# A change to a kernel

A Trainium2 kernel in Tile. Each change is traced through the code before it is run; then its result is given, and at the end why.

## The inputs

From the reference program:

~~~python
kernel_name = 'mk_seq_preln_d1_jaxref_r4_64e654'
~~~

The reference program's inputs, by name, type and shape:

~~~text
L0_attn_X: float32 [8, 2048, 256]
L0_attn_W_Q: float32 [256, 256]
L0_attn_W_K: float32 [256, 256]
L0_attn_W_V: float32 [256, 256]
L0_ffn_w_gate: float32 [704, 256]
L0_ffn_w_up: float32 [704, 256]
L0_ffn_w_down: float32 [256, 704]
~~~

## The kernel

This version passes the check below.

~~~python
from contextlib import ExitStack
import concourse.bass as bass
import concourse.tile as tile
from concourse import mybir
from concourse._compat import with_exitstack
from concourse.bass import ts
from concourse.masks import make_identity
F32 = mybir.dt.float32
BF16 = mybir.dt.bfloat16
AF = mybir.ActivationFunctionType
ALU = mybir.AluOpType
AX = mybir.AxisListType
P = 128
GROUP = 512
BPG = GROUP // P
BAND = 8
QBLK = 16
EPS = 1e-5
SIXTH = 1.0 / 6.0
@with_exitstack
def preln_xpos_retention_fp4_ffn_kernel(
    ctx: ExitStack,
    tc: tile.TileContext,
    x: bass.AP,
    w_q: bass.AP,
    w_k: bass.AP,
    w_v: bass.AP,
    w_gate: bass.AP,
    w_up: bass.AP,
    w_down: bass.AP,
    rope: bass.AP,
    decay: bass.AP,
    out: bass.AP,
):
    nc = tc.nc
    B, L, H = x.shape
    F = w_gate.shape[0]
    HC = H // P
    NB = L // P
    NG = L // GROUP
    FH = F // 2
    FC = -(-F // P)
    WR = 88
    WC = F // WR
    cpool = ctx.enter_context(tc.tile_pool(name="consts", bufs=1))
    act_p = ctx.enter_context(tc.tile_pool(name="acts", bufs=4))
    prob_p = ctx.enter_context(tc.tile_pool(name="probs", bufs=2))
    ffn_p = ctx.enter_context(tc.tile_pool(name="ffn", bufs=2))
    small = ctx.enter_context(tc.tile_pool(name="small", bufs=4))
    ps_s = ctx.enter_context(tc.tile_pool(name="ps_s", bufs=2, space=bass.MemoryType.PSUM))
    ps_t = ctx.enter_context(tc.tile_pool(name="ps_t", bufs=2, space=bass.MemoryType.PSUM))
    ps_m = ctx.enter_context(tc.tile_pool(name="ps_m", bufs=2, space=bass.MemoryType.PSUM))
    x_tiles = {}
    def load_x(b, g):
        if b >= B:
            return
        t = act_p.tile([P, BPG, H], F32, tag="x", bufs=5, name=f"x_{b}_{g}")
        nc.sync.dma_start(
            t, x[b, g * GROUP : (g + 1) * GROUP, :].rearrange("(c p) d -> p c d", p=P)
        )
        x_tiles[b, g] = t
    load_x(0, 0)
    ident = cpool.tile([P, P], F32, name="ident")
    make_identity(nc, ident)
    neg_half = cpool.tile([P, BPG], F32, name="neg_half")
    nc.gpsimd.memset(neg_half, -0.5)
    w_pair = {}
    for name, src in (("q", w_q), ("k", w_k)):
        raw = prob_p.tile([P, L], F32, tag="p", name=f"w{name}_raw")[:, : HC * H]
        raw = raw.rearrange("p (c d) -> p c d", c=HC)
        nc.sync.dma_start(raw, src.rearrange("(c p) d -> p c d", p=P))
        t = cpool.tile([P, HC, 2, H // 2], F32, name=f"w{name}_pair")
        for half in range(2):
            nc.vector.tensor_copy(t[:, :, half, :], raw[:, :, half::2])
        w_pair[name] = t
    wv_sb = cpool.tile([P, HC, H], F32, name="wv_sb")
    nc.sync.dma_start(wv_sb, w_v.rearrange("(c p) d -> p c d", p=P))
    rope_sb = cpool.tile([P, 4, L], F32, name="rope_sb")
    for g in range(NG):
        nc.sync.dma_start(
            rope_sb[:, :, ts(g, GROUP)],
            rope[:, :, g * GROUP : (g + 1) * GROUP].rearrange("t p l -> p t l"),
        )
        if g + 1 < NG:
            load_x(0, g + 1)
    decay_sb = cpool.tile([P, 2 * BAND + 1, P], F32, name="decay_sb")
    nc.sync.dma_start(decay_sb, decay)
    wg_t = cpool.tile([P, HC, F], F32, name="wg_t")
    wu_t = cpool.tile([P, HC, F], F32, name="wu_t")
    wd_t = cpool.tile([P, FC, H], F32, name="wd_t")
    def layernorm_scale(mv, n, name):
        r = small.tile([P, BPG], F32, tag="rstd", name=f"rstd_{name}")
        nc.vector.tensor_scalar(r[:, :n], mv[:, :n, 1], EPS, None, ALU.add)
        nc.gpsimd.tensor_tensor(r[:, :n], r[:, :n], neg_half[:, :n], ALU.pow)
        return r
    def fp4(t, rows, n, name):
        nb = n // QBLK
        v = t[:rows, :n]
        v3 = v.rearrange("p (k e) -> p k e", e=QBLK)
        amax = small.tile([P, F // QBLK], F32, tag="amax", bufs=2, name=f"amax_{name}")[:rows, :nb]
        y = small.tile([P, F // QBLK], F32, tag="sixth", bufs=2, name=f"sixth_{name}")[:rows, :nb]
        res = small.tile([P, F // QBLK], F32, tag="res", bufs=2, name=f"res_{name}")[:rows, :nb]
        scale = small.tile([P, F // QBLK], F32, tag="scale", name=f"scale_{name}")[:rows, :nb]
        inv = small.tile([P, F // QBLK], F32, tag="inv", bufs=2, name=f"inv_{name}")[:rows, :nb]
        nc.vector.tensor_reduce(amax, v3, AX.X, ALU.max, apply_absolute_value=True)
        nc.vector.tensor_scalar(y, amax, SIXTH, None, ALU.mult)
        nc.vector.scalar_tensor_tensor(res, y, -4.0, amax, ALU.mult, ALU.add)
        nc.vector.scalar_tensor_tensor(res, y, -2.0, res, ALU.mult, ALU.add)
        nc.vector.scalar_tensor_tensor(scale, res, SIXTH, y, ALU.mult, ALU.add)
        nc.vector.tensor_scalar(scale, scale, 1e-12, None, ALU.max)
        nc.vector.reciprocal(inv, scale)
        nc.gpsimd.tensor_tensor(
            v3, v3, inv.unsqueeze(2).broadcast_to([rows, nb, QBLK]), ALU.mult
        )
        mag = ffn_p.tile([P, F], F32, tag="mag", name=f"mag_{name}")[:rows, :n]
        sgn = ffn_p.tile([P, F], BF16, tag="sgn", name=f"sgn_{name}")[:rows, :n]
        lo = ffn_p.tile([P, F], BF16, tag="lo", name=f"lo_{name}")[:rows, :n]
        hi = ffn_p.tile([P, F], BF16, tag="hi", name=f"hi_{name}")[:rows, :n]
        nc.scalar.activation(mag, v, AF.Abs)
        nc.scalar.activation(sgn, v, AF.Sign)
        nc.vector.tensor_scalar(hi, mag, 5.0, 2.0, ALU.is_gt, ALU.mult)
        for mid in (3.5, 2.5):
            nc.vector.scalar_tensor_tensor(hi, mag, mid, hi, ALU.is_gt, ALU.add)
        nc.vector.tensor_scalar(lo, mag, 1.75, None, ALU.is_gt)
        for mid in (1.25, 0.75, 0.25):
            nc.vector.scalar_tensor_tensor(lo, mag, mid, lo, ALU.is_gt, ALU.add)
        nc.vector.scalar_tensor_tensor(hi, lo, 0.5, hi, ALU.mult, ALU.add)
        nc.gpsimd.tensor_tensor(hi, hi, sgn, ALU.mult)
        nc.gpsimd.tensor_tensor(
            v3,
            hi.rearrange("p (k e) -> p k e", e=QBLK),
            scale.unsqueeze(2).broadcast_to([rows, nb, QBLK]),
            ALU.mult,
        )
    def ffn_weights():
        for name, src, dst in (("g", w_gate, wg_t), ("u", w_up, wu_t)):
            raw = prob_p.tile([P, L], F32, tag="p", name=f"w{name}_rows")
            nc.sync.dma_start(
                raw[:WR, : WC * H].rearrange("p (c k) -> p c k", c=WC),
                src.rearrange("(c p) k -> p c k", p=WR),
            )
            for c2 in range(WC // 2):
                fp4(raw[:, c2 * 2 * H : (c2 + 1) * 2 * H], WR, 2 * H, f"w{name}{c2}")
                pt = ps_t.tile([P, 512], F32, tag="t", name=f"pt_w{name}{c2}")
                for kc in range(HC):
                    for j in range(2):
                        nc.tensor.transpose(
                            pt[:, (kc * 2 + j) * WR : (kc * 2 + j + 1) * WR],
                            raw[:WR, (c2 * 2 + j) * H + kc * P : (c2 * 2 + j) * H + (kc + 1) * P],
                            ident[:WR, :WR],
                        )
                nc.scalar.copy(
                    dst[:, :, c2 * 2 * WR : (c2 + 1) * 2 * WR],
                    pt[:, : HC * 2 * WR].rearrange("p (k r) -> p k r", k=HC),
                )
        raw = prob_p.tile([P, L], F32, tag="p", name="wd_rows")
        nc.sync.dma_start(
            raw[:, : HC * F].rearrange("p (c k) -> p c k", c=HC),
            w_down.rearrange("(c p) k -> p c k", p=P),
        )
        for c in range(HC):
            fp4(raw[:, c * F : (c + 1) * F], P, F, f"wd{c}")
        for fc in range(FC):
            w = min(P, F - fc * P)
            pt = ps_t.tile([P, 512], F32, tag="t", name=f"pt_wd{fc}")
            for c in range(HC):
                nc.tensor.transpose(
                    pt[:w, ts(c, P)], raw[:, c * F + fc * P : c * F + fc * P + w], ident
                )
            nc.scalar.copy(wd_t[:w, fc, :], pt[:w, :H])
    qt, kt, vt = {}, {}, {}
    def project(b, g):
        xt = x_tiles[b, g]
        mv = small.tile([P, BPG, 2], F32, tag="mv4", bufs=2, name=f"mv_{b}_{g}")
        for c in range(BPG):
            st = small.tile([P, 6], F32, tag="st", name=f"st_{b}_{g}_{c}")
            nc.vector.bn_stats(st, xt[:, c, :])
            nc.vector.bn_aggr(mv[:, c, :], st)
        rstd = layernorm_scale(mv, BPG, f"a{b}_{g}")
        xn_t = act_p.tile([P, HC, GROUP], F32, tag="xn_t", bufs=2, name=f"xnt_{b}_{g}")
        for c2 in range(BPG // 2):
            pt = ps_t.tile([P, HC, 2, P], F32, tag="t", name=f"pt_x_{b}_{g}_{c2}")
            for j in range(2):
                c = c2 * 2 + j
                xn = ffn_p.tile([P, H], F32, tag="xn", bufs=1, name=f"xn_{b}_{g}_{c}")
                nc.vector.tensor_scalar(
                    xn, xt[:, c, :], mv[:, c, 0:1], rstd[:, c : c + 1], ALU.subtract, ALU.mult
                )
                for hc in range(HC):
                    nc.tensor.transpose(pt[:, hc, j, :], xn[:, ts(hc, P)], ident)
            nc.scalar.copy(
                xn_t[:, :, c2 * 2 * P : (c2 + 1) * 2 * P], pt.rearrange("p h j t -> p h (j t)")
            )
        for name, dst, row in (("q", qt, 0), ("k", kt, 2)):
            cos = rope_sb[:, row, ts(g, GROUP)]
            sin = rope_sb[:, row + 1, ts(g, GROUP)]
            pp = ps_s.tile([P, 2, GROUP], F32, tag="s", name=f"pp_{name}_{b}_{g}")
            for half in range(2):
                for hc in range(HC):
                    nc.tensor.matmul(
                        pp[:, half, :],
                        w_pair[name][:, hc, half, :],
                        xn_t[:, hc, :],
                        start=(hc == 0),
                        stop=(hc == HC - 1),
                    )
            t = act_p.tile([P, 2, GROUP], F32, tag=f"{name}t", name=f"{name}t_{b}_{g}")
            for half, (op, other) in enumerate(((ALU.subtract, 1), (ALU.add, 0))):
                rot = act_p.tile([P, GROUP], F32, tag="rot", bufs=2, name=f"rot_{name}{half}_{b}_{g}")
                nc.vector.tensor_tensor(t[:, half, :], pp[:, half, :], cos, ALU.mult)
                nc.vector.tensor_tensor(rot, pp[:, other, :], sin, ALU.mult)
                nc.gpsimd.tensor_tensor(t[:, half, :], t[:, half, :], rot, op)
            dst[b, g] = t
        v = act_p.tile([P, BPG, H], F32, tag="vt", name=f"v_{b}_{g}")
        for c2 in range(BPG // 2):
            pv = ps_m.tile([P, 2, H], F32, tag="m", name=f"pv_{b}_{g}_{c2}")
            for j in range(2):
                for hc in range(HC):
                    nc.tensor.matmul(
                        pv[:, j, :],
                        xn_t[:, hc, ts(c2 * 2 + j, P)],
                        wv_sb[:, hc, :],
                        start=(hc == 0),
                        stop=(hc == HC - 1),
                    )
            nc.scalar.copy(v[:, c2 * 2 : (c2 + 1) * 2, :], pv)
        vt[b, g] = v
    prob = {}
    def scores(n):
        b, i = divmod(n, NB)
        q = qt[b, i // BPG]
        pss = []
        m2 = small.tile([P, 2], F32, tag="m2", name=f"m2_{n}")
        for half in range(2):
            ps = ps_s.tile([P, 2, GROUP], F32, tag="s", name=f"s_{n}_{half}")
            for dc in range(2):
                for j in range(2):
                    nc.tensor.matmul(
                        ps[:, j, :],
                        q[:, dc, ts(i % BPG, P)],
                        kt[b, half * 2 + j][:, dc, :],
                        start=(dc == 0),
                        stop=(dc == 1),
                    )
            nc.vector.tensor_reduce(m2[:, half : half + 1], ps, AX.XY, ALU.max)
            pss.append(ps)
        nmax = small.tile([P, 1], F32, tag="nmax", name=f"nmax_{n}")
        nc.vector.tensor_reduce(nmax, m2, AX.X, ALU.max, negate=True)
        pr = prob_p.tile([P, L], F32, tag="p", name=f"p_{n}")
        sums = small.tile([P, 2], F32, tag="sums", name=f"sums_{n}")
        for half in range(2):
            nc.scalar.activation(
                pr[:, half * 2 * GROUP : (half + 1) * 2 * GROUP],
                pss[half].rearrange("p j k -> p (j k)"),
                AF.Exp,
                bias=nmax,
                accum_out=sums[:, half : half + 1],
            )
        prob[n] = (pr, sums)
    mid = {}
    def attend(n):
        b, i = divmod(n, NB)
        pr, sums = prob.pop(n)
        lo, hi = max(0, i - BAND), min(NB - 1, i + BAND)
        po = ps_m.tile([P, H], F32, tag="m", name=f"o_{n}")
        for j0 in range(lo, hi + 1, 4):
            w = min(4, hi + 1 - j0)
            pt = ps_t.tile([P, 4, P], F32, tag="t", name=f"pt_p_{n}_{j0}")
            for j in range(w):
                nc.tensor.transpose(pt[:, j, :], pr[:, ts(j0 + j, P)], ident)
            p_t = prob_p.tile([P, 4, P], F32, tag="p_t", bufs=4, name=f"p_t_{n}_{j0}")
            d0 = j0 - i + BAND
            nc.vector.tensor_tensor(p_t[:, :w, :], pt[:, :w, :], decay_sb[:, d0 : d0 + w, :], ALU.mult)
            for j in range(w):
                k = j0 + j
                nc.tensor.matmul(
                    po,
                    p_t[:, j, :],
                    vt[b, k // BPG][:, k % BPG, :],
                    start=(k == lo),
                    stop=(k == hi),
                )
        rs = small.tile([P, 1], F32, tag="rs", name=f"rs_{n}")
        nc.vector.tensor_tensor(rs, sums[:, 0:1], sums[:, 1:2], ALU.add)
        nc.vector.reciprocal(rs, rs)
        x1 = ffn_p.tile([P, H], F32, tag="x1", bufs=4, name=f"x1_{n}")
        nc.vector.scalar_tensor_tensor(
            x1, po, rs, x_tiles[b, i // BPG][:, i % BPG, :], ALU.mult, ALU.add
        )
        st = small.tile([P, 6], F32, tag="st", name=f"st2_{n}")
        mv = small.tile([P, 1, 2], F32, tag="mv1", bufs=2, name=f"mv2_{n}")
        nc.vector.bn_stats(st, x1)
        nc.vector.bn_aggr(mv[:, 0, :], st)
        rstd = layernorm_scale(mv, 1, f"f{n}")
        xq = ffn_p.tile([P, H], F32, tag="xq", name=f"xq_{n}")
        nc.vector.tensor_scalar(xq, x1, mv[:, 0, 0:1], rstd[:, 0:1], ALU.subtract, ALU.mult)
        fp4(xq, P, H, f"x{n}")
        mid[n] = (x1, xq)
    hid = {}
    def gate_up(n):
        x1, xq = mid.pop(n)
        pt = ps_t.tile([P, HC, P], F32, tag="t", name=f"pt_xq_{n}")
        for hc in range(HC):
            nc.tensor.transpose(pt[:, hc, :], xq[:, ts(hc, P)], ident)
        xq_t = ffn_p.tile([P, HC, P], F32, tag="xq_t", name=f"xq_t_{n}")
        nc.scalar.copy(xq_t, pt)
        sl = ffn_p.tile([P, F], F32, tag="silu", bufs=1, name=f"silu_{n}")
        h = ffn_p.tile([P, F], F32, tag="h", name=f"h_{n}")
        for half in range(2):
            cols = ts(half, FH)
            for w, last in ((wg_t, False), (wu_t, True)):
                pm = ps_m.tile([P, FH], F32, tag="m", name=f"gu_{n}_{half}_{int(last)}")
                for hc in range(HC):
                    nc.tensor.matmul(
                        pm, xq_t[:, hc, :], w[:, hc, cols], start=(hc == 0), stop=(hc == HC - 1)
                    )
                if last:
                    nc.vector.tensor_tensor(h[:, cols], pm, sl[:, cols], ALU.mult)
                else:
                    nc.scalar.activation(sl[:, cols], pm, AF.Silu)
        fp4(h, P, F, f"h{n}")
        hid[n] = (x1, h)
    def down(n):
        b, i = divmod(n, NB)
        x1, h = hid.pop(n)
        h_t = ffn_p.tile([P, FC, P], F32, tag="h_t", bufs=1, name=f"h_t_{n}")
        for f0 in range(0, FC, 4):
            nf = min(4, FC - f0)
            pt = ps_t.tile([P, 4, P], F32, tag="t", name=f"pt_h_{n}_{f0}")
            full = 0
            for j in range(nf):
                w = min(P, F - (f0 + j) * P)
                full += w == P
                nc.tensor.transpose(
                    pt[:w, j, :], h[:, (f0 + j) * P : (f0 + j) * P + w], ident
                )
            nc.scalar.copy(h_t[:, f0 : f0 + full, :], pt[:, :full, :])
            if full < nf:
                w = F - (FC - 1) * P
                nc.scalar.copy(h_t[:w, FC - 1, :], pt[:w, nf - 1, :])
        pd = ps_m.tile([P, H], F32, tag="m", name=f"d_{n}")
        for fc in range(FC):
            w = min(P, F - fc * P)
            nc.tensor.matmul(pd, h_t[:w, fc, :], wd_t[:w, fc, :], start=(fc == 0), stop=(fc == FC - 1))
        o = ffn_p.tile([P, H], F32, tag="o", name=f"out_{n}")
        nc.vector.tensor_tensor(o, pd, x1, ALU.add)
        nc.sync.dma_start(out[b, ts(i, P), :], o)
    total = B * NB
    for n in range(total + 3):
        b, i = divmod(n, NB)
        first = n < total and i == 0
        if first:
            if n >= 1:
                attend(n - 1)
            for g in range(NG):
                project(b, g)
            load_x(b + 1, 0)
        if n < total:
            scores(n)
        if n == 0:
            ffn_weights()
        if not first and 0 <= n - 1 < total:
            attend(n - 1)
            bp, ip = divmod(n - 1, NB)
            if ip % BPG == BPG - 1 and ip // BPG + 1 < NG:
                load_x(bp + 1, ip // BPG + 1)
        if 0 <= n - 2 < total:
            gate_up(n - 2)
        if 0 <= n - 3 < total:
            down(n - 3)
def _rope_tables(np, L, D):
    f4 = np.float32
    half = D // 2
    at = np.arange(L, dtype=f4)
    base = ((np.arange(0, D, 2, dtype=f4) + f4(0.4 * D)) / f4(1.4 * D)).astype(np.float64)
    power = (at / f4(512.0)).astype(np.float64)
    scale = (base[:, None] ** power[None, :]).astype(f4)
    expo = (np.arange(half, dtype=f4) / f4(half)).astype(np.float64)
    inv_freq = f4(1.0) / (10000.0**expo).astype(f4)
    angle = (inv_freq[:, None] * at[None, :]).astype(np.float64)
    cos, sin = np.cos(angle).astype(f4), np.sin(angle).astype(f4)
    inverse = f4(1.0) / scale
    return np.ascontiguousarray(np.stack([cos * scale, sin * scale, cos * inverse, sin * inverse]))
def _decay_blocks(np):
    at = np.arange(P)
    away = np.arange(-BAND, BAND + 1) * P
    d = np.abs(away[None, :, None] + at[:, None, None] - at[None, None, :])
    return (np.float64(np.float32(0.9)) ** d).astype(np.float32)
_INS = [
    "L0_attn_X", "L0_attn_W_Q", "L0_attn_W_K", "L0_attn_W_V",
    "L0_ffn_w_gate", "L0_ffn_w_up", "L0_ffn_w_down",
]
def kernel(**inputs):
    import numpy as _np
    import concourse.bacc as _bacc
    from concourse.bass_utils import run_bass_kernel_spmd as _run
    nc = _bacc.Bacc("TRN2", target_bir_lowering=False, num_devices=1)
    given = {name: _np.ascontiguousarray(inputs[name]) for name in _INS}
    shape = given["L0_attn_X"].shape
    given["rope"] = _rope_tables(_np, shape[1], shape[2])
    given["decay"] = _decay_blocks(_np)
    arrays, args = {}, []
    for name, a in given.items():
        arrays[f"in_{name}_dram"] = a
        args.append(
            nc.dram_tensor(f"in_{name}_dram", a.shape, mybir.dt.from_np(a.dtype), kind="ExternalInput").ap()
        )
    args.append(nc.dram_tensor("out_0_dram", shape, F32, kind="ExternalOutput").ap())
    with tile.TileContext(nc) as tc:
        preln_xpos_retention_fp4_ffn_kernel(tc, *args)
    r = _run(nc, [arrays], core_ids=[0])
    return r.results[0]["out_0_dram"]
~~~

## The check

Each version is built for the chip and then run in the instruction-level simulator with its race detector on. The run must end, and the outputs must be finite and agree with the reference within bounds. A version can fail by a data race, a semaphore race, a deadlock, NaN or inf, wrong values, a read of memory that it has not written, or a refusal by the build. The simulator fills memory that was never written with NaN and refuses most reads of bytes that still belong to an earlier tile. Tile gives a tile its slot at its first write; tiles of one tag take their slots in the order in which the code first writes them, while other ready work may be reordered; a deadlock over slots is found when the kernel is built. The race detector takes semaphore waits and drains, with what follows from them, as order. Queue order serves between TensorE's matmuls and transposes, except in the row-tile case below; on another engine it does not order a compute instruction's write after an earlier compute instruction's read, whatever the distance. It also counts as data races, when nothing orders them, two engines on one PSUM bank and 32-partition quadrant, reads included; two matmuls from different row tiles of one tiling mode into one bank and quadrant; and two Pool instructions in which different Q7 cores both read or both write the same 16 partitions, the cores being counted from each operand's start partition. A wait on an engine's compute instruction covers its earlier compute instructions. Most reads of SBUF or PSUM bytes last written under another tensor's name are refused, padding included.

## Change 1, to the kernel above

~~~diff
--- before.py
+++ after.py
@@ -93,7 +93,7 @@
         nc.vector.tensor_scalar(r[:, :n], mv[:, :n, 1], EPS, None, ALU.add)
         nc.gpsimd.tensor_tensor(r[:, :n], r[:, :n], neg_half[:, :n], ALU.pow)
         return r
-    def fp4(t, rows, n, name):
+    def fp4_normalize(t, rows, n, name):
         nb = n // QBLK
         v = t[:rows, :n]
         v3 = v.rearrange("p (k e) -> p k e", e=QBLK)
@@ -114,10 +114,14 @@
         )
         mag = ffn_p.tile([P, F], F32, tag="mag", name=f"mag_{name}")[:rows, :n]
         sgn = ffn_p.tile([P, F], BF16, tag="sgn", name=f"sgn_{name}")[:rows, :n]
-        lo = ffn_p.tile([P, F], BF16, tag="lo", name=f"lo_{name}")[:rows, :n]
-        hi = ffn_p.tile([P, F], BF16, tag="hi", name=f"hi_{name}")[:rows, :n]
         nc.scalar.activation(mag, v, AF.Abs)
         nc.scalar.activation(sgn, v, AF.Sign)
+        return v3, mag, sgn, scale, name
+    def fp4_round(v3, mag, sgn, scale, name):
+        rows, nb, _ = v3.shape
+        n = nb * QBLK
+        lo = ffn_p.tile([P, F], BF16, tag="lo", bufs=1, name=f"lo_{name}")[:rows, :n]
+        hi = ffn_p.tile([P, F], BF16, tag="hi", name=f"hi_{name}")[:rows, :n]
         nc.vector.tensor_scalar(hi, mag, 5.0, 2.0, ALU.is_gt, ALU.mult)
         for mid in (3.5, 2.5):
             nc.vector.scalar_tensor_tensor(hi, mag, mid, hi, ALU.is_gt, ALU.add)
@@ -140,7 +144,7 @@
                 src.rearrange("(c p) k -> p c k", p=WR),
             )
             for c2 in range(WC // 2):
-                fp4(raw[:, c2 * 2 * H : (c2 + 1) * 2 * H], WR, 2 * H, f"w{name}{c2}")
+                fp4_round(*fp4_normalize(raw[:, c2 * 2 * H : (c2 + 1) * 2 * H], WR, 2 * H, f"w{name}{c2}"))
                 pt = ps_t.tile([P, 512], F32, tag="t", name=f"pt_w{name}{c2}")
                 for kc in range(HC):
                     for j in range(2):
@@ -159,7 +163,7 @@
             w_down.rearrange("(c p) k -> p c k", p=P),
         )
         for c in range(HC):
-            fp4(raw[:, c * F : (c + 1) * F], P, F, f"wd{c}")
+            fp4_round(*fp4_normalize(raw[:, c * F : (c + 1) * F], P, F, f"wd{c}"))
         for fc in range(FC):
             w = min(P, F - fc * P)
             pt = ps_t.tile([P, 512], F32, tag="t", name=f"pt_wd{fc}")
@@ -225,7 +229,7 @@
                     )
             nc.scalar.copy(v[:, c2 * 2 : (c2 + 1) * 2, :], pv)
         vt[b, g] = v
-    prob = {}
+    raw_scores, prob = {}, {}
     def scores(n):
         b, i = divmod(n, NB)
         q = qt[b, i // BPG]
@@ -246,6 +250,9 @@
             pss.append(ps)
         nmax = small.tile([P, 1], F32, tag="nmax", name=f"nmax_{n}")
         nc.vector.tensor_reduce(nmax, m2, AX.X, ALU.max, negate=True)
+        raw_scores[n] = (pss, nmax)
+    def exponentials(n):
+        pss, nmax = raw_scores.pop(n)
         pr = prob_p.tile([P, L], F32, tag="p", name=f"p_{n}")
         sums = small.tile([P, 2], F32, tag="sums", name=f"sums_{n}")
         for half in range(2):
@@ -263,14 +270,22 @@
         pr, sums = prob.pop(n)
         lo, hi = max(0, i - BAND), min(NB - 1, i + BAND)
         po = ps_m.tile([P, H], F32, tag="m", name=f"o_{n}")
-        for j0 in range(lo, hi + 1, 4):
-            w = min(4, hi + 1 - j0)
+        def turned(j0, w):
             pt = ps_t.tile([P, 4, P], F32, tag="t", name=f"pt_p_{n}_{j0}")
             for j in range(w):
                 nc.tensor.transpose(pt[:, j, :], pr[:, ts(j0 + j, P)], ident)
             p_t = prob_p.tile([P, 4, P], F32, tag="p_t", bufs=4, name=f"p_t_{n}_{j0}")
             d0 = j0 - i + BAND
-            nc.vector.tensor_tensor(p_t[:, :w, :], pt[:, :w, :], decay_sb[:, d0 : d0 + w, :], ALU.mult)
+            nc.vector.tensor_tensor(
+                p_t[:, :w, :], pt[:, :w, :], decay_sb[:, d0 : d0 + w, :], ALU.mult
+            )
+            return p_t
+        chunks = [(j0, min(4, hi + 1 - j0)) for j0 in range(lo, hi + 1, 4)]
+        ahead = turned(*chunks[0])
+        for c, (j0, w) in enumerate(chunks):
+            p_t = ahead
+            if c + 1 < len(chunks):
+                ahead = turned(*chunks[c + 1])
             for j in range(w):
                 k = j0 + j
                 nc.tensor.matmul(
@@ -294,36 +309,41 @@
         rstd = layernorm_scale(mv, 1, f"f{n}")
         xq = ffn_p.tile([P, H], F32, tag="xq", name=f"xq_{n}")
         nc.vector.tensor_scalar(xq, x1, mv[:, 0, 0:1], rstd[:, 0:1], ALU.subtract, ALU.mult)
-        fp4(xq, P, H, f"x{n}")
         mid[n] = (x1, xq)
+        return fp4_normalize(xq, P, H, f"x{n}")
     hid = {}
-    def gate_up(n):
+    def turn_xq(n):
         x1, xq = mid.pop(n)
         pt = ps_t.tile([P, HC, P], F32, tag="t", name=f"pt_xq_{n}")
         for hc in range(HC):
             nc.tensor.transpose(pt[:, hc, :], xq[:, ts(hc, P)], ident)
         xq_t = ffn_p.tile([P, HC, P], F32, tag="xq_t", name=f"xq_t_{n}")
         nc.scalar.copy(xq_t, pt)
-        sl = ffn_p.tile([P, F], F32, tag="silu", bufs=1, name=f"silu_{n}")
+        mid[n] = (x1, xq_t)
+    def gate_up(n):
+        x1, xq_t = mid.pop(n)
+        pss = []
+        for what, w in (("gate", wg_t), ("up", wu_t)):
+            ps = ps_s.tile([P, 2, GROUP], F32, tag="s", name=f"{what}_{n}")
+            for hc in range(HC):
+                for half in range(2):
+                    nc.tensor.matmul(
+                        ps[:, half, :FH],
+                        xq_t[:, hc, :],
+                        w[:, hc, ts(half, FH)],
+                        start=(hc == 0),
+                        stop=(hc == HC - 1),
+                    )
+            pss.append(ps[:, :, :FH])
+        sl = ffn_p.tile([P, 2, FH], F32, tag="silu", bufs=1, name=f"silu_{n}")
+        nc.scalar.activation(sl, pss[0], AF.Silu)
         h = ffn_p.tile([P, F], F32, tag="h", name=f"h_{n}")
-        for half in range(2):
-            cols = ts(half, FH)
-            for w, last in ((wg_t, False), (wu_t, True)):
-                pm = ps_m.tile([P, FH], F32, tag="m", name=f"gu_{n}_{half}_{int(last)}")
-                for hc in range(HC):
-                    nc.tensor.matmul(
-                        pm, xq_t[:, hc, :], w[:, hc, cols], start=(hc == 0), stop=(hc == HC - 1)
-                    )
-                if last:
-                    nc.vector.tensor_tensor(h[:, cols], pm, sl[:, cols], ALU.mult)
-                else:
-                    nc.scalar.activation(sl[:, cols], pm, AF.Silu)
-        fp4(h, P, F, f"h{n}")
+        nc.vector.tensor_tensor(h.rearrange("p (j f) -> p j f", j=2), pss[1], sl, ALU.mult)
         hid[n] = (x1, h)
-    def down(n):
-        b, i = divmod(n, NB)
+        return fp4_normalize(h, P, F, f"h{n}")
+    def turn_h(n):
         x1, h = hid.pop(n)
-        h_t = ffn_p.tile([P, FC, P], F32, tag="h_t", bufs=1, name=f"h_t_{n}")
+        h_t = ffn_p.tile([P, FC, P], F32, tag="h_t", name=f"h_t_{n}")
         for f0 in range(0, FC, 4):
             nf = min(4, FC - f0)
             pt = ps_t.tile([P, 4, P], F32, tag="t", name=f"pt_h_{n}_{f0}")
@@ -338,36 +358,61 @@
             if full < nf:
                 w = F - (FC - 1) * P
                 nc.scalar.copy(h_t[:w, FC - 1, :], pt[:w, nf - 1, :])
+        hid[n] = (x1, h_t)
+    def down(n):
+        b, i = divmod(n, NB)
+        x1, h_t = hid.pop(n)
         pd = ps_m.tile([P, H], F32, tag="m", name=f"d_{n}")
         for fc in range(FC):
             w = min(P, F - fc * P)
-            nc.tensor.matmul(pd, h_t[:w, fc, :], wd_t[:w, fc, :], start=(fc == 0), stop=(fc == FC - 1))
+            nc.tensor.matmul(
+                pd, h_t[:w, fc, :], wd_t[:w, fc, :], start=(fc == 0), stop=(fc == FC - 1)
+            )
         o = ffn_p.tile([P, H], F32, tag="o", name=f"out_{n}")
         nc.vector.tensor_tensor(o, pd, x1, ALU.add)
         nc.sync.dma_start(out[b, ts(i, P), :], o)
     total = B * NB
+    def feed_forward(n, more, halves):
+        if 0 <= n - 2 < total:
+            halves.append(gate_up(n - 2))
+        more(1)
+        for half in halves:
+            if half is not None:
+                fp4_round(*half)
+        more(2)
+        if 0 <= n - 3 < total:
+            down(n - 3)
+        more(3)
+    def turn(n):
+        if 0 <= n - 2 < total:
+            turn_xq(n - 2)
+        if 0 <= n - 3 < total:
+            turn_h(n - 3)
     for n in range(total + 3):
         b, i = divmod(n, NB)
-        first = n < total and i == 0
-        if first:
-            if n >= 1:
-                attend(n - 1)
-            for g in range(NG):
-                project(b, g)
+        if n < total and i == 0:
+            turn(n)
+            halves = [attend(n - 1)] if n else []
+            project(b, 0)
+            feed_forward(n, lambda g: project(b, g), halves)
             load_x(b + 1, 0)
+            scores(n)
+            exponentials(n)
+            if n == 0:
+                ffn_weights()
+            continue
         if n < total:
             scores(n)
-        if n == 0:
-            ffn_weights()
-        if not first and 0 <= n - 1 < total:
-            attend(n - 1)
+        turn(n)
+        if n < total:
+            exponentials(n)
+        halves = []
+        if n - 1 < total:
+            halves.append(attend(n - 1))
             bp, ip = divmod(n - 1, NB)
             if ip % BPG == BPG - 1 and ip // BPG + 1 < NG:
                 load_x(bp + 1, ip // BPG + 1)
-        if 0 <= n - 2 < total:
-            gate_up(n - 2)
-        if 0 <= n - 3 < total:
-            down(n - 3)
+        feed_forward(n, lambda g: None, halves)
 def _rope_tables(np, L, D):
     f4 = np.float32
     half = D // 2
~~~

### Trace

1. Hunks in order.
 - `fp4` splits into `fp4_normalize` (amax, scale, inv, mag, sgn) and `fp4_round` (lo, hi, write-back); tag `lo` gets `bufs=1`.
 - The weight calls become `fp4_round(*fp4_normalize(...))`.
 - `scores` stores `raw_scores[n]`; `exponentials` writes `p_{n}` from it.
 - `attend` transposes one chunk ahead (tags `t`, `p_t`) and returns a normalized half.
 - `turn_xq` makes `xq_t`; `gate_up` takes two `s` tiles (2 banks each), and `silu` becomes `[P, 2, FH]`.
 - `turn_h` fills `h_t`, whose `bufs=1` is removed, so it takes the default 2 of `ffn`; `down` only multiplies.
 - The main loop is reordered with `feed_forward` and `turn`.

2. Sizes. `q` is `[P, 2, GROUP]` with `H // 2` rows per half filling 128, so H = 256 and HC = 2. `kt[b, half * 2 + j]` gives NG = 4, L = 2048. F is 88·WC. `raw[:WR, : WC * H]` within L gives WC ≤ 8, and `mag` at n = 2H = 512 needs F ≥ 512. F = 528 would make FC = 5 and the last chunk `full` = 0 (an empty copy `pt[:, :0, :]`). So F = 704, FC = 6, FH = 352.

3. Names. After the split, does `fp4_round` miss a name? It uses v3, mag, sgn, scale, name, and takes rows, nb from `v3.shape`; `v` is not used after the split. `lambda g: project(b, g)` runs in the same trip, so `b` is current.

4. Dataflow. At n = 5: `turn_xq(3)` reads xq_3, made by `attend(3)` in trip 4 and rounded in trip 4's `for half in halves`. `turn_h(2)` reads h_2, made by `gate_up(2)` in trip 4 and rounded there. `gate_up(3)` pops xq_t_3; `down(2)` pops h_t_2. At n = 0 `turn` does nothing, `halves` is empty, and the weights are quantized before the first `gate_up(0)` in trip 2. At n = total + 2 only `turn_h` and `down` of total − 1 run. Every pop has its entry.

5. PSUM. `ps_s` 2×2 banks, `ps_t` 2×1, `ps_m` 2×1: 8 banks, unchanged. The gate matmuls write `ps[:, half, :FH]`: 352·4 = 1408 bytes at the start of a bank each, so the two open groups are in different banks and one `start` does not clear the other's bits. VectorE reads one PSUM input (`pss[1]`) and one SBUF input (`sl`), which is legal.

6. Slot cycles. Could `s` lock? In a trip n < total with i > 0, `s_n_0` and `s_n_1` fill both slots; `turn` uses only tag `t` in PSUM; `exponentials(n)` drains them before gate and up. It writes `p_n` in the slot of p_{n-2}, last read in `attend(n-2)` one trip earlier. For `t`, chunk 1's transposes take the second slot while chunk 0 is drained by VectorE into `p_t` (4 slots), independent of the matmuls. `mag`/`sgn`: attend's and gate_up's halves fill two slots, and both are rounded before the next normalize. `lo` with one slot: the first round's `hi` update reads it before the second writes. `x1`: n−1, n−2, n−3 live among 4. No cycle appears.

7. Batch switch. At i = 0, `attend(n-1)` comes before `project(b, 0)`, so the old vt slots are freed in code order; kt and qt were last read by `scores(n-1)`. `load_x(b + 1, 0)` takes the slot of x(b−1, 3), read last in that attend. This order holds.

8. SBUF space. Growth is one more `h_t` slot, 6·128·4 = 3072 bytes, less one `lo` slot, 704·2 = 1408: net +1664 bytes per partition. Does it fit? Slots are rounded to 32 bytes.
 - consts: ident 512, neg_half 32, w pairs 4096, wv 2048, rope 4·2048·4 = 32768, decay 17·512 = 8704, wg and wu 11264, wd 6144. Sum 65568.
 - acts: x 5·4096 = 20480, xn_t 8192, qt 16384, kt 16384, rot 4096, vt 16384. Sum 81920.
 - probs: p 16384, p_t 8192. Sum 24576.
 - ffn: mag 5632, sgn 2816, lo 1408, hi 2816, xn 1024, x1 4096, xq 2048, xq_t 2048, silu 2816, h 5632, h_t 6144, o 2048. Sum 38528.
 - small: rstd 128, amax/sixth/res/inv 4·2·192 = 1536, scale 768, mv4 64, mv1 64, st/m2/nmax/sums/rs 640. Sum 3200.
 Total 65568 + 81920 + 24576 + 38528 + 3200 = 213792.

9. The limit. The Trainium skill's SBUF page gives 224 KiB active less 16 KiB of DMA descriptor scratch, about 208 KiB: 229376 − 16384 = 212992. The new total exceeds it by 800 bytes. The version before is 213792 − 1664 = 212128, which fits with 864 spare, consistent with its pass.

10. Does the rounding decide it? Without rounding, neg_half is 16 and small is 64 + 1408 + 704 + 64 + 96 + 32 + 16 + 32 + 16 + 16 = 2448. The total is then 213792 − 16 − 752 = 213024, still 32 bytes over. Either count fails at 212992. The page says "≈208 KiB", so a slightly higher true limit stays possible; this is the remaining doubt.

11. Weighing. Dataflow, PSUM and slot order hold through the steps above. The second `h_t` slot costs more than the saved `lo` slot and the spare room together (3072 against 1408 + 864 = 2272). Allocation comes before any simulation, so on these sums the build is expected to refuse the kernel for lack of SBUF space.

Verdict before the run: the build refuses it (chance of passing: 12 in 100).

### Result

The version was refused by the build.

~~~text
ValueError: Not enough space for pool "small" with 3.125 kb per partition, max_allocated=0 in MemoryType.SB. There was 2.1875 kb per partition left
  Pool allocated at kernel.py:49
  line 455, in kernel: preln_xpos_retention_fp4_ffn_kernel(tc, *args)
~~~

## Trying a fix

Steps 8 and 9 found it. Pool "small" asks 3.125 kb (step 8's 3200 bytes) with 2.1875 kb (2240) left, so 960 are missing and the real limit is 212832. Dropping `bufs=1` from `h_t` added 3072; restoring it suffices, and `turn_h` and `down` stay split.

~~~diff
--- before.py
+++ after.py
@@ -344,5 +344,5 @@
     def turn_h(n):
         x1, h = hid.pop(n)
-        h_t = ffn_p.tile([P, FC, P], F32, tag="h_t", name=f"h_t_{n}")
+        h_t = ffn_p.tile([P, FC, P], F32, tag="h_t", bufs=1, name=f"h_t_{n}")
         for f0 in range(0, FC, 4):
             nf = min(4, FC - f0)
~~~

The total falls from 213792 to 210720 bytes, which leaves 2112 under the limit of 212832. With one slot, `turn_h` of a trip waits for the matmuls of `down` in the trip before; those come earlier in the code and need nothing later, so no slot cycle arises. The other tags keep their counts. What remains is a fault in the reordered loop that the refusal hid; steps 4 to 7 show none. Chance of passing: 90 in 100.

The patched version passed the check.

The run confirms that one `h_t` slot brings the pools within SBUF and that the reordered loop then passes; the patched version was not run on a chip. The patch cures the fault: the space is no longer asked for. It gives up the second `h_t` slot, so the `h_t` copies of `turn_h` cannot overlap the `down` of the trip before. By the sum, `bufs=1` on `hi` would free 1408 bytes instead, not run.

## Why change 1 failed

Every pool must fit in what the pools before it leave of a partition; the rule comes from the message. Before the change, `bufs=1` on `h_t` held that tag to one slot of the pool's default two, and the earlier kernel, at 212128 bytes, had 704 spare. The net growth of 1664 passes that by 960. The limit so derived lies 160 below the 212992 that the Trainium skill's SBUF size table gives as approximate; the printed lines do not explain the 160.

On a chip. The build refuses this version, so no program exists and nothing reaches a chip.

The trace in hindsight. The forecast was right, and steps 8 and 9 decided it. The sum 213792 and `small` at 3200 stand; the latter settles the rounding doubt of step 10 and fits F = 704, since 528 or 616 would give a smaller `small`.

Step 9 is false in the limit: it turns the page's approximate figure into 212992, and its differences of 800 and 864 are right only against that. Against the limit of 212832 the shortfall is 960 and the earlier kernel's spare room is 704. Step 11 repeats this in "1408 + 864 = 2272"; the right value is 1408 + 704 = 2112. Step 10 left open a limit slightly above 212992; it lies below.

To carry over. When a change drops `bufs=1` from a tag or adds a slot in a kernel whose SBUF is nearly full, add up all pools in padded bytes and compare the net growth with the spare room, treating the table's 208 KiB as approximate.
